# Separate completion signal for the last residual tile at the end of the FFN block

A Trainium2 kernel in raw Bass, reviewed for correctness before it was run.

## The reference

~~~python
import numpy as np
import jax
import jax.numpy as jnp
def _softmax(x, axis=-1):
    return jax.nn.softmax(x, axis=axis)
def _gelu(x):
    return jax.nn.gelu(x, approximate=True)
def _silu(x):
    return jax.nn.silu(x)
def _sigmoid(x):
    return jax.nn.sigmoid(x)
def _layernorm(x, axis=-1, eps=1e-05):
    m = jnp.mean(x, axis=axis, keepdims=True)
    v = jnp.var(x, axis=axis, keepdims=True)
    return (x - m) / jnp.sqrt(v + eps)
def _scatter_add(tgt, idx, src, axis=0):
    return tgt.at[idx].add(src)
def _segment_sum(src, seg, n):
    return jax.ops.segment_sum(src, seg, n)
kernel_name = 'mk_recurrent_d1_jaxref_r8_c43bff'
def setup_inputs(seed: int=0):
    np.random.seed(seed)
    _w = jnp.asarray
    def _L0_attn_setup():
        import jax, jax.numpy as jnp
        import numpy as np
        HIDDEN = 512
        HEAD_DIM = 128
        N_Q_HEADS = 32
        N_KV_HEADS = 8
        SLIDING_WINDOW = 128
        ROPE_THETA = 10000.0
        BATCH, SEQ = (1, 256)
        def _rope(t, pos):
            d = t.shape[-1]
            half = d // 2
            inv_freq = ROPE_THETA ** (-jnp.arange(half, dtype=jnp.float32) / half)
            ang = pos[:, None].astype(jnp.float32) * inv_freq[None, :]
            cos = jnp.cos(ang)[None, :, None, :]
            sin = jnp.sin(ang)[None, :, None, :]
            t1, t2 = (t[..., :half], t[..., half:])
            return jnp.concatenate([t1 * cos - t2 * sin, t1 * sin + t2 * cos], axis=-1)
        key = jax.random.key(seed)
        ks = jax.random.split(key, 5)
        w_scale = HIDDEN ** (-0.5)
        return {'x': jax.random.normal(ks[0], (BATCH, SEQ, HIDDEN), jnp.float32), 'wq': jax.random.normal(ks[1], (HIDDEN, N_Q_HEADS * HEAD_DIM), jnp.float32) * w_scale, 'wk': jax.random.normal(ks[2], (HIDDEN, N_KV_HEADS * HEAD_DIM), jnp.float32) * w_scale, 'wv': jax.random.normal(ks[3], (HIDDEN, N_KV_HEADS * HEAD_DIM), jnp.float32) * w_scale, 'wo': jax.random.normal(ks[4], (N_Q_HEADS * HEAD_DIM, HIDDEN), jnp.float32) * w_scale}
    _L0_attn_in = _L0_attn_setup()
    def _L0_ffn_setup():
        import jax, jax.numpy as jnp
        import numpy as np
        GROUP_SIZE = 128
        def dequantize(imatrix, scales, zeros, group_size, out_dtype):
            rs = jnp.repeat(scales, group_size, axis=0)
            rz = jnp.repeat(zeros, group_size, axis=0)
            return ((imatrix.astype(rs.dtype) - rz.astype(rs.dtype)) * rs).astype(out_dtype)
        key = jax.random.key(seed)
        ks = jax.random.split(key, 10)
        H, I, G = (512, 1792, GROUP_SIZE)
        B, S = (4, 256)
        x = jax.random.normal(ks[0], (B, S, H), dtype=jnp.float32)
        gate_w = jax.random.randint(ks[1], (H, I), 0, 16, dtype=jnp.int32)
        gate_z = jax.random.randint(ks[2], (H // G, I), 0, 16, dtype=jnp.int32)
        gate_s = jax.random.uniform(ks[3], (H // G, I), dtype=jnp.float32) * 0.01
        up_w = jax.random.randint(ks[4], (H, I), 0, 16, dtype=jnp.int32)
        up_z = jax.random.randint(ks[5], (H // G, I), 0, 16, dtype=jnp.int32)
        up_s = jax.random.uniform(ks[6], (H // G, I), dtype=jnp.float32) * 0.01
        down_w = jax.random.randint(ks[7], (I, H), 0, 16, dtype=jnp.int32)
        down_z = jax.random.randint(ks[8], (I // G, H), 0, 16, dtype=jnp.int32)
        down_s = jax.random.uniform(ks[9], (I // G, H), dtype=jnp.float32) * 0.01
        return {'x': x, 'gate_w': gate_w, 'gate_z': gate_z, 'gate_s': gate_s, 'up_w': up_w, 'up_z': up_z, 'up_s': up_s, 'down_w': down_w, 'down_z': down_z, 'down_s': down_s}
    _L0_ffn_in = _L0_ffn_setup()
    _d = {'L0_attn_x': _L0_attn_in['x'], 'L0_attn_wq': _L0_attn_in['wq'], 'L0_attn_wk': _L0_attn_in['wk'], 'L0_attn_wv': _L0_attn_in['wv'], 'L0_attn_wo': _L0_attn_in['wo'], 'L0_ffn_gate_w': _L0_ffn_in['gate_w'], 'L0_ffn_gate_z': _L0_ffn_in['gate_z'], 'L0_ffn_gate_s': _L0_ffn_in['gate_s'], 'L0_ffn_up_w': _L0_ffn_in['up_w'], 'L0_ffn_up_z': _L0_ffn_in['up_z'], 'L0_ffn_up_s': _L0_ffn_in['up_s'], 'L0_ffn_down_w': _L0_ffn_in['down_w'], 'L0_ffn_down_z': _L0_ffn_in['down_z'], 'L0_ffn_down_s': _L0_ffn_in['down_s']}
    _x0 = _d['L0_attn_x']
    _d['L0_attn_x'] = jax.random.normal(jax.random.fold_in(jax.random.key(seed), 1), (2, 512, 512), dtype=_x0.dtype)
    del _x0
    return _d
def reference(L0_attn_x, L0_attn_wq, L0_attn_wk, L0_attn_wv, L0_attn_wo, L0_ffn_gate_w, L0_ffn_gate_z, L0_ffn_gate_s, L0_ffn_up_w, L0_ffn_up_z, L0_ffn_up_s, L0_ffn_down_w, L0_ffn_down_z, L0_ffn_down_s):
    def _L0_attn_ref(x, wq, wk, wv, wo):
        import jax, jax.numpy as jnp
        import numpy as np
        HIDDEN = 512
        HEAD_DIM = 128
        N_Q_HEADS = 32
        N_KV_HEADS = 8
        SLIDING_WINDOW = 128
        ROPE_THETA = 10000.0
        BATCH, SEQ = (1, 256)
        def _rope(t, pos):
            d = t.shape[-1]
            half = d // 2
            inv_freq = ROPE_THETA ** (-jnp.arange(half, dtype=jnp.float32) / half)
            ang = pos[:, None].astype(jnp.float32) * inv_freq[None, :]
            cos = jnp.cos(ang)[None, :, None, :]
            sin = jnp.sin(ang)[None, :, None, :]
            t1, t2 = (t[..., :half], t[..., half:])
            return jnp.concatenate([t1 * cos - t2 * sin, t1 * sin + t2 * cos], axis=-1)
        B, S, _ = x.shape
        G = N_Q_HEADS // N_KV_HEADS
        sm_scale = HEAD_DIM ** (-0.5)
        q = (x @ wq).reshape(B, S, N_Q_HEADS, HEAD_DIM)
        k = (x @ wk).reshape(B, S, N_KV_HEADS, HEAD_DIM)
        v = (x @ wv).reshape(B, S, N_KV_HEADS, HEAD_DIM)
        pos = jnp.arange(S)
        q = _rope(q, pos)
        k = _rope(k, pos)
        qg = q.reshape(B, S, N_KV_HEADS, G, HEAD_DIM)
        scores = jnp.einsum('bqhgd,bshd->bhgqs', qg, k) * sm_scale
        i = pos[:, None]
        j = pos[None, :]
        allowed = (j <= i) & (j > i - SLIDING_WINDOW)
        neg = jnp.finfo(scores.dtype).min
        scores = jnp.where(allowed[None, None, None], scores, neg)
        attn = jax.nn.softmax(scores, axis=-1)
        out = jnp.einsum('bhgqs,bshd->bqhgd', attn, v).reshape(B, S, N_Q_HEADS * HEAD_DIM)
        return out @ wo
    def _L0_ffn_ref(x, gate_w, gate_z, gate_s, up_w, up_z, up_s, down_w, down_z, down_s):
        import jax, jax.numpy as jnp
        import numpy as np
        GROUP_SIZE = 128
        def dequantize(imatrix, scales, zeros, group_size, out_dtype):
            rs = jnp.repeat(scales, group_size, axis=0)
            rz = jnp.repeat(zeros, group_size, axis=0)
            return ((imatrix.astype(rs.dtype) - rz.astype(rs.dtype)) * rs).astype(out_dtype)
        dt = x.dtype
        gate_proj = dequantize(gate_w, gate_s, gate_z, GROUP_SIZE, dt)
        up_proj = dequantize(up_w, up_s, up_z, GROUP_SIZE, dt)
        down_proj = dequantize(down_w, down_s, down_z, GROUP_SIZE, dt)
        gate = jax.nn.silu(jnp.dot(x, gate_proj))
        up = jnp.dot(x, up_proj)
        return jnp.dot(gate * up, down_proj)
    x = L0_attn_x
    xn = _layernorm(x, axis=-1)
    s = _L0_attn_ref(xn, L0_attn_wq, L0_attn_wk, L0_attn_wv, L0_attn_wo)
    g = _silu(_L0_ffn_ref(xn, L0_ffn_gate_w, L0_ffn_gate_z, L0_ffn_gate_s, L0_ffn_up_w, L0_ffn_up_z, L0_ffn_up_s, L0_ffn_down_w, L0_ffn_down_z, L0_ffn_down_s))
    x = x + s * g
    return x
_drawn_inputs = setup_inputs
def setup_inputs(seed=0):
    import zlib
    import numpy as np
    out = dict(_drawn_inputs(seed))
    spreads = {}
    factors = {}
    for name, (base, spread) in spreads.items():
        noise = np.random.default_rng([zlib.crc32(name.encode()), seed]).standard_normal(out[name].shape)
        drawn = base * np.exp(spread * noise) if base else spread * noise
        out[name] = jnp.asarray(drawn.astype(out[name].dtype))
    for name, factor in factors.items():
        out[name] = (out[name] * factor).astype(out[name].dtype)
    return out
~~~

## The kernel before

This version passed the check below.

Parts that the change does not touch are left out, as marked.

~~~python
from contextlib import ExitStack
import numpy as np
import concourse.bass as bass
from concourse import mybir
F32 = mybir.dt.float32
F32R = mybir.dt.float32r
I32 = mybir.dt.int32
ALU = mybir.AluOpType
ACT = mybir.ActivationFunctionType
P = 128
BATCH, SEQ, HID = 2, 512, 512
TOK = BATCH * SEQ
KT = HID // P
TT = TOK // P
QB = SEQ // P
NKV, GQ = 8, 4
INTER = 1792
NI = INTER // P
PAIRS = NI // 2
EPS = 1e-5
MASKED = -3.0e38
def wait(eng, sem, count):
    if isinstance(count, int) and count <= 0:
        return
    eng.wait_ge(sem, count)
def three_passes(pe, out, stat, mov, first, last):
    pe.matmul(out, stat[1], mov[0], start=first, stop=False)
    pe.matmul(out, stat[0], mov[1], start=False, stop=False)
    return pe.matmul(out, stat[0], mov[0], start=False, stop=last)
class Shared:
    WORK = 11
    ROPE_AT = 9
    RING, DQ = 3, 2
    def __init__(self, nc, ctx):
        sb = lambda name, shape, dt=F32: ctx.enter_context(nc.sbuf_tensor(name, shape, dt))
        sem = lambda name: ctx.enter_context(nc.semaphore(name))
        self.ident = sb("ident_sb", [P, P])
        self.xt_hi = sb("xt_hi", [P, KT, TOK], F32R)
        self.xt_lo = sb("xt_lo", [P, KT, TOK], F32R)
        self.y = sb("y", [P, TT, HID])
        self.work = sb("work", [P, self.WORK, 512])
        self.w_hi = sb("w_hi", [P, 6, KT, P], F32R)
        self.w_lo = sb("w_lo", [P, 6, KT, P], F32R)
        self.ps = ctx.enter_context(nc.psum_tensor("ps", [P, 8, 512], F32))
        self.raw_in = [sem(f"ffn_raw_in{s}") for s in range(self.RING)]
        self.zero_off = sem("zero_off")
        self.scaled = sem("scaled")
        self.w_hi_done = sem("ffn_w_hi_done")
        self.w_split = sem("ffn_w_split")
        self.gu_ready = sem("gu_ready")
    def raw(self, s):
        w, z, sc = (self.work[:, 3 * s + i, :] for i in range(3))
        return w.bitcast(I32), z.bitcast(I32), sc
    def dq(self, q):
        return self.work[:, 3 * self.RING + q, :]
    def gate_up(self, pe, e, kind):
        ii, hf = ORDER[e]
        s, cols = FfnWeights.slot_of(kind, ii), slice(hf * 512, (hf + 1) * 512)
        for k in range(KT):
            last = three_passes(pe, self.ps[:, 2 * (e % 2) + kind, :], (self.w_hi[:, s, k, :], self.w_lo[:, s, k, :]),
                                (self.xt_hi[:, k, cols], self.xt_lo[:, k, cols]), k == 0, k == KT - 1)
        last.then_inc(self.gu_ready, 1)
GATE, UP, DOWN = 0, 1, 2
ORDER = [(0, 0), (0, 1), (1, 0), (1, 1)]
FIRST = [(GATE, 0), (UP, 0)]
IN_BODY = [(GATE, 1, 0), (UP, 1, 0), (DOWN, 0, 0), (GATE, 0, 1), (UP, 0, 1), (DOWN, 1, 0)]
IN_LAST = [(GATE, 1, 0), (UP, 1, 0), (DOWN, 0, 0), (DOWN, 1, 0)]
BESIDE = [(0,), (1,), (2, 3), (4, 5)]
BESIDE_LAST = [(0,), (1,), (2,), (3,)]
EARLY = 2
ZEROED = 4
class FfnWeights:
    def __init__(self, sh, weights):
        self.sh, self.weights = sh, weights
    @staticmethod
    def slot_of(kind, ii):
        return 4 + ii if kind == DOWN else 2 * ii + kind
    @staticmethod
    def index(n, at):
        return n * 6 + (2 + at)
    @staticmethod
    def piece(at):
        return FIRST[at + 2] if at < 0 else IN_BODY[at][:2]
    @staticmethod
    def ring_slot(at):
        return (2 + at) % Shared.RING
    def load(self, eng, n, at, kind, ii, pair):
        sh, s = self.sh, self.ring_slot(at)
        gate_w, gate_z, gate_s, up_w, up_z, up_s, down_w, down_z, down_s = self.weights
        to_w, to_z, to_s = sh.raw(s)
        wait(eng, sh.w_split, self.index(n, at) - sh.RING + 1)
        cols = bass.ds(pair * (2 * P) + ii * P, P)
        if kind == DOWN:
            row = bass.ds(pair * 2 + ii, 1)
            spread = lambda t: t[row, :].rearrange("a c -> (a c)").partition_broadcast(P)
            eng.dma_start(to_w, down_w[cols, :]).then_inc(sh.raw_in[s], 16)
            eng.dma_start(to_z, spread(down_z)).then_inc(sh.raw_in[s], 16)
            eng.dma_start(to_s, spread(down_s)).then_inc(sh.raw_in[s], 16)
        else:
            w, z, sc = (gate_w, gate_z, gate_s) if kind == GATE else (up_w, up_z, up_s)
            cut = lambda t: t.rearrange("p (k c) -> p k c", k=KT)
            eng.dma_start(cut(to_w), w[:, cols].rearrange("(k p) c -> p k c", p=P)).then_inc(sh.raw_in[s], 16)
            eng.dma_start(cut(to_z), z[:, cols].partition_broadcast(P)).then_inc(sh.raw_in[s], 16)
            eng.dma_start(cut(to_s), sc[:, cols].partition_broadcast(P)).then_inc(sh.raw_in[s], 16)
    def dequantise(self, dve, n, at):
        sh, s, q = self.sh, self.ring_slot(at), at % Shared.DQ
        k = self.index(n, at)
        w, z, sc = sh.raw(s)
        dve.wait_ge(sh.raw_in[s], (n * 2 + ((2 + at) // sh.RING + 1)) * 48)
        wait(dve, sh.w_split, k - sh.DQ + 1)
        dve.tensor_tensor(sh.dq(q), w, z, ALU.subtract).then_inc(sh.zero_off, 1)
        dve.wait_ge(sh.zero_off, k + 1)
        dve.tensor_tensor(sh.dq(q), sh.dq(q), sc, ALU.mult).then_inc(sh.scaled, 1)
    def target(self, kind, ii):
        flat = lambda w: w[:, self.slot_of(kind, ii), :, :].rearrange("p k c -> p (k c)")
        return flat(self.sh.w_hi), flat(self.sh.w_lo)
    def hi(self, act, n, at, kind, ii):
        act.wait_ge(self.sh.scaled, self.index(n, at) + 1)
        act.activation(self.target(kind, ii)[0], self.sh.dq(at % Shared.DQ), ACT.Copy).then_inc(self.sh.w_hi_done, 1)
    def lo(self, pool, n, at, kind, ii):
        hi, lo = self.target(kind, ii)
        pool.wait_ge(self.sh.w_hi_done, self.index(n, at) + 1)
        pool.tensor_tensor(lo, self.sh.dq(at % Shared.DQ), hi.bitcast(F32), ALU.subtract).then_inc(self.sh.w_split, 1)
def ffn_block(nc, sh, fw, x, out):
    gu_ready = sh.gu_ready
    with ExitStack() as ctx:
        sb = lambda name, shape, dt=F32: ctx.enter_context(nc.sbuf_tensor(name, shape, dt))
        sem = lambda name: ctx.enter_context(nc.semaphore(name))
        sil = sb("sil", [P, 2, 512])
        mid = sb("mid", [P, 2, 512])
        mid_hi = sb("mid_hi", [P, 2, TOK], F32R)
        mid_lo = sb("mid_lo", [P, 2, TOK], F32R)
        acc = sb("ffn_acc", [P, TT, HID])
        res = sb("res", [P, TT, HID])
        ps = sh.ps
        ps_down = ps[:, 4:8, :]
        gate_of = lambda t: ps[:, t % 4, :]
        silu_done = sem("silu_done")
        mid_done = sem("mid_done")
        mid_hi_done = sem("mid_hi_done")
        mid_split = sem("mid_split")
        down_ready = sem("down_ready")
        acc_done = sem("acc_done")
        res_in = sem("res_in")
        gate_done = sem("gate_done")
        gated = sem("gated")
        joined = sem("joined")
        stored = sem("stored")
        block = ctx.enter_context(nc.Block())
        def pieces(n, last, e):
            if last:
                return [(at, *IN_LAST[at]) for at in BESIDE_LAST[e]]
            return [(at, *IN_BODY[at]) for at in BESIDE[e] if not (first(n) and at < EARLY)]
        def first(n):
            return isinstance(n, int) and n == 0
        def over_pairs(eng, body):
            body(0, False)
            with eng.Fori(1, PAIRS - 1) as n:
                body(n, False)
            body(PAIRS - 1, True)
        @block.sync
        def _(sp):
            def body(n, last):
                for e in range(4):
                    for at, kind, ii, ahead in pieces(n, last, e):
                        fw.load(sp, n, at, kind, ii, n + ahead if ahead else n)
            over_pairs(sp, body)
            sp.dma_start(res[:, :, :], x.rearrange("(t p) h -> p t h", p=P)).then_inc(res_in, 16)
            for t in range(TT):
                sp.wait_ge(joined, t + 1)
                sp.dma_start(out[t * P:(t + 1) * P, :], res[:, t, :]).then_inc(stored, 16)
            sp.wait_ge(stored, 16 * TT)
        @block.tensor
        def _(pe):
            def gate_up(n, e):
                ii = ORDER[e][0]
                for kind in (GATE, UP):
                    wait(pe, sh.w_split, (fw.index(n, kind) if ii else fw.index(n, kind - 3)) + 1)
                    if kind == GATE:
                        wait(pe, silu_done, n * 4 + (e - 1))
                    else:
                        wait(pe, mid_done, n * 4 + (e - 1))
                    sh.gate_up(pe, e, kind)
            def down(after, t, last=False):
                pe.wait_ge(mid_split, after * 4 + (-1 if t < TT // 2 else 0))
                pe.wait_ge(sh.w_split, fw.index(after, -3 if last else -1) + 1)
                pe.wait_ge(acc_done, after * TT + (ZEROED - TT + t - 4 + 1))
                for ii in range(2):
                    done = three_passes(pe, ps_down[:, t % 4, :],
                                        (mid_hi[:, ii, t * P:(t + 1) * P], mid_lo[:, ii, t * P:(t + 1) * P]),
                                        fw.target(DOWN, ii), ii == 0, ii == 1)
                done.then_inc(down_ready, 1)
            def body(n, last):
                for e in range(2 if first(n) else 0, 4):
                    gate_up(n, e)
                    if e < 2:
                        for t in range(4 * e, 4 * e + 4):
                            down(n, t)
            over_pairs(pe, body)
            for t in range(TT):
                down(PAIRS, t, True)
        @block.scalar
        def _(act):
            def silu(n, e):
                act.wait_ge(gu_ready, n * 8 + (2 * e + 1))
                wait(act, mid_done, n * 4 + (e - 1))
                act.activation(sil[:, e % 2, :], ps[:, 2 * (e % 2) + GATE, :], ACT.Silu).then_inc(silu_done, 1)
            def hi_of_mid(n, e):
                ii, hf = ORDER[e]
                act.wait_ge(mid_done, n * 4 + (e + 1))
                if e < 2 and not first(n):
                    act.wait_ge(down_ready, n * TT - (TT - 4 * (e + 1)))
                act.activation(mid_hi[:, ii, hf * 512:(hf + 1) * 512], mid[:, e % 2, :], ACT.Copy).then_inc(mid_hi_done, 1)
            def body(n, last):
                for e in range(4):
                    split = pieces(n, last, e)
                    for at, kind, ii, _ahead in split[:1]:
                        fw.hi(act, n, at, kind, ii)
                    silu(n, e)
                    for at, kind, ii, _ahead in split[1:]:
                        fw.hi(act, n, at, kind, ii)
                    hi_of_mid(n, e)
            over_pairs(act, body)
            for t in range(TT):
                act.wait_ge(acc_done, ZEROED + TT * (PAIRS - 1) + t + 1)
                wait(act, gated, t - 3)
                act.activation(gate_of(t), acc[:, t, :], ACT.Silu).then_inc(gate_done, 1)
        @block.gpsimd
        def _(pool):
            def split_mid(n, e):
                ii, hf = ORDER[e]
                pool.wait_ge(mid_hi_done, n * 4 + (e + 1))
                cols = slice(hf * 512, (hf + 1) * 512)
                pool.tensor_tensor(mid_lo[:, ii, cols], mid[:, e % 2, :], mid_hi[:, ii, cols].bitcast(F32),
                                   ALU.subtract).then_inc(mid_split, 1)
            def body(n, last):
                for e in range(4):
                    for at, kind, ii, _ahead in pieces(n, last, e):
                        fw.lo(pool, n, at, kind, ii)
                    split_mid(n, e)
            for t in range(0, TT, TT // ZEROED):
                pool.memset(acc[:, t:t + TT // ZEROED, :], 0.0).then_inc(acc_done, 1)
            over_pairs(pool, body)
            for t in range(TT - 1):
                if t == 0:
                    pool.wait_ge(res_in, 16)
                pool.wait_ge(gated, t + 1)
                pool.tensor_tensor(res[:, t, :], acc[:, t, :], res[:, t, :], ALU.add).then_inc(joined, 1)
        @block.vector
        def _(dve):
            def middle(n, e):
                dve.wait_ge(gu_ready, n * 8 + (2 * e + 2))
                dve.wait_ge(silu_done, n * 4 + (e + 1))
                wait(dve, mid_split, n * 4 + (e - 1))
                dve.tensor_tensor(mid[:, e % 2, :], sil[:, e % 2, :], ps[:, 2 * (e % 2) + UP, :], ALU.mult).then_inc(mid_done, 1)
            def accumulate(after, t):
                dve.wait_ge(down_ready, after * TT + (t + 1 - TT))
                dve.tensor_tensor(acc[:, t, :], ps_down[:, t % 4, :], acc[:, t, :], ALU.add).then_inc(acc_done, 1)
            def gate(t):
                dve.wait_ge(gate_done, t + 1)
                dve.tensor_tensor(acc[:, t, :], gate_of(t), sh.y[:, t, :], ALU.mult).then_inc(gated, 1)
            def body(n, last):
                for e in range(4):
                    for at, _kind, _ii, _ahead in pieces(n, last, e):
                        fw.dequantise(dve, n, at)
                    middle(n, e)
                    if e < 2 and not first(n):
                        for t in range(4 * e, 4 * e + 4):
                            accumulate(n, t)
            dve.wait_ge(acc_done, ZEROED)
            over_pairs(dve, body)
            for t in range(TT):
                accumulate(PAIRS, t)
                if t >= 1:
                    gate(t - 1)
            gate(TT - 1)
            dve.wait_ge(gated, TT)
            dve.wait_ge(joined, TT - 1)
            dve.tensor_tensor(res[:, TT - 1, :], acc[:, TT - 1, :], res[:, TT - 1, :], ALU.add).then_inc(joined, 1)
def attention_block(nc, sh, fw, x, wq, wk, wv, wo, cos_in, sin_in, causal_in, keep_in, ident_in):
    K_, Q_, V_, WO_ = 0, 1, 5, 6
    NPIECE = 10
    RING = 5
    UNITS = NKV * BATCH
    ident, xt_hi, xt_lo, y, w_hi, w_lo = sh.ident, sh.xt_hi, sh.xt_lo, sh.y, sh.w_hi, sh.w_lo
    raw = [sh.work[:, s, :] for s in range(RING)]
    roped = sh.work[:, Shared.ROPE_AT:Shared.ROPE_AT + 2, :]
    xin = y
    PROJ = 7
    TURN = 6
    with ExitStack() as ctx:
        sb = lambda name, shape, dt=F32: ctx.enter_context(nc.sbuf_tensor(name, shape, dt))
        sem = lambda name: ctx.enter_context(nc.semaphore(name))
        q_hi = sb("q_hi", [P, 2, GQ, SEQ], F32R)
        q_lo = sb("q_lo", [P, 2, GQ, SEQ], F32R)
        v_t = sb("v_t", [P, SEQ])
        v_hi = sb("v_hi", [P, 2, QB, P], F32R)
        v_lo = sb("v_lo", [P, 2, QB, P], F32R)
        probs = sb("probs", [P, GQ, P])
        o_hi = sb("o_hi", [P, 2, GQ, P], F32R)
        o_lo = sb("o_lo", [P, 2, GQ, P], F32R)
        k_hi = sb("k_hi", [P, 2, SEQ], F32R)
        k_lo = sb("k_lo", [P, 2, SEQ], F32R)
        pt_hi = sb("pt_hi", [P, 2, GQ * P], F32R)
        pt_lo = sb("pt_lo", [P, 2, GQ * P], F32R)
        wo_hi = sb("wo_hi", [P, 2 * GQ * HID], F32R)
        wo_lo = sb("wo_lo", [P, 2 * GQ * HID], F32R)
        cos = sb("cos", [P, SEQ])
        sin = sb("sin", [P, SEQ])
        kept = sb("kept", [P, 2, GQ * P])
        causal = sb("causal_sb", [P, P])
        keep = sb("keep_sb", [P, 2, P])
        neg_max = sb("neg_max", [P, GQ])
        total = sb("total", [P, GQ])
        waited = sb("waited", [P, 1])
        preload = sb("preload", [P, 2])
        inv = sb("inv", [P, GQ])
        stats = sb("stats", [P, TT, 6])
        mv = sb("mv", [P, TT, 2])
        var, root, r0, r2, corr, rstd = (sb(name, [P, TT]) for name in ("var", "root", "r0", "r2", "corr", "rstd"))
        ps = sh.ps
        ps_proj = ps[:, 0:3, :]
        ps_pt = ps[:, 3, :]
        ps_score = ps[:, 4:6, :].rearrange("p a (h w c) -> p (a h) w c", h=2, w=2)
        ps_o = ps[:, 6, :]
        ps_y = ps[:, 7, :]
        x_in = [sem(f"x_in{t}") for t in range(TT)]
        ident_ld = sem("ident_ld")
        stat_done = sem("stat_done")
        var_done = sem("var_done")
        root_done = sem("root_done")
        newton = sem("newton")
        xn_done = sem("xn_done")
        turned = sem("turned")
        xt_hi_done = sem("xt_hi_done")
        xt_done = sem("xt_done")
        y_zeroed = sem("y_zeroed")
        table_in = sem("table_in")
        raw_in = [sem(f"att_raw_in{s}") for s in range(RING)]
        w_hi_done = sem("w_hi_done")
        w_split = sem("w_split")
        proj_ready = sem("proj_ready")
        proj_drained = sem("proj_drained")
        v_hi_done = sem("v_hi_done")
        sin_done = sem("sin_done")
        cos_done = sem("cos_done")
        rope_hi = sem("rope_hi")
        rope_split = sem("rope_split")
        scores_ready = sem("scores_ready")
        folded = sem("folded")
        max_done = sem("max_done")
        exp_done = sem("exp_done")
        inv_done = sem("inv_done")
        probs_ready = sem("probs_ready")
        pt_ready = sem("pt_ready")
        kept_done = sem("kept_done")
        pt_hi_done = sem("pt_hi_done")
        pt_split = sem("pt_split")
        o_ready = sem("o_ready")
        o_hi_done = sem("o_hi_done")
        o_split = sem("o_split")
        y_ready = sem("y_ready")
        y_added = sem("y_added")
        block = ctx.enter_context(nc.Block())
        def over_heads(eng, body):
            body(0, False)
            with eng.Fori(1, NKV - 1) as g:
                body(g, False)
            body(NKV - 1, True)
        def windows(j):
            return range(0 if j else 1, 2)
        def parts(unit, j):
            return unit * (2 * QB - 1) + (2 * j - 1 if j else 0)
        def load_weight(eng, g, p):
            s = p % RING
            wait(eng, w_split, g * NPIECE + (p - RING + 1))
            if p >= WO_:
                src = wo[bass.ds(g * (GQ * P) + (p - WO_) * P, P), :]
                dst = raw[s][:, :]
            else:
                w, col = (wk, g * P) if p == K_ else (wv, g * P) if p == V_ else (wq, g * (GQ * P) + (p - Q_) * P)
                src = w[:, bass.ds(col, P)].rearrange("(k p) c -> p k c", p=P)
                dst = raw[s][:, :].rearrange("p (k c) -> p k c", k=KT)
            eng.dma_start(dst, src).then_inc(raw_in[s], 16)
        def split_target(g, p):
            if p < WO_:
                flat = lambda w: w[:, p, :, :].rearrange("p k c -> p (k c)")
                return flat(w_hi), flat(w_lo)
            half = (g & 1) * (GQ * HID)
            at = bass.ds(half + (p - WO_) * HID, HID)
            return wo_hi[:, at], wo_lo[:, at]
        def weight_hi(act, g, p):
            act.wait_ge(raw_in[p % RING], g * 32 + (p // RING + 1) * 16)
            act.activation(split_target(g, p)[0], raw[p % RING][:, :], ACT.Copy).then_inc(w_hi_done, 1)
        def weight_lo(pool, g, p):
            pool.wait_ge(w_hi_done, g * NPIECE + (p + 1))
            hi, lo = split_target(g, p)
            pool.tensor_tensor(lo, raw[p % RING][:, :], hi.bitcast(F32), ALU.subtract).then_inc(w_split, 1)
        SPLIT_AT = {(0, 0): (0,), (0, 1): (1,), (0, 2): (2,), (0, 3): (3, 4), (1, 0): (5,), (1, 1): (6,),
                    (1, 2): (7, 8), (1, 3): (9,)}
        FFN_AT = {(0, 3): (-2,), (1, 0): (-1,), (1, 1): (0,), (1, 2): (1,)}
        BEFORE, AFTER = (1, 3, 5), (2, 4, None)
        BANK = ((0, 1, 2, 0, 1, 2, 0), (1, 2, 0, 1, 2, 0, 1))
        FREE = ((-1, 0, -2), (-2, -1, 0))
        bank = lambda b, k: ps_proj[:, BANK[b][k], :]
        GROUP = TT // 2
        @block.sync
        def _(sp):
            def load_x(tiles):
                for t in tiles:
                    sp.dma_start(xin[:, t, :], x[t * P:(t + 1) * P, :]).then_inc(x_in[t], 16)
            load_x(range(0, GROUP, 2))
            for p in range(2):
                load_weight(sp, 0, p)
            load_x(range(GROUP, TT, 2))
            sp.dma_start(cos[:, :], cos_in).then_inc(table_in, 16)
            sp.dma_start(sin[:, :], sin_in).then_inc(table_in, 16)
            sp.dma_start(causal[:, :], causal_in).then_inc(table_in, 16)
            sp.dma_start(keep[:, :, :], keep_in).then_inc(table_in, 16)
            for p in range(2, NPIECE):
                load_weight(sp, 0, p)
            def body(g, last):
                if not last:
                    for p in range(NPIECE):
                        load_weight(sp, g + 1, p)
            over_heads(sp, body)
            sp.wait_ge(w_split, NKV * NPIECE)
            for at in range(-2, EARLY):
                fw.load(sp, 0, at, *fw.piece(at), 0)
        @block.tensor
        def _(pe):
            def project(g, unit, b, k):
                wait(pe, w_split, g * NPIECE + (k + 1))
                wait(pe, proj_drained, unit * PROJ + (k - 2 if k >= 3 else FREE[b][k]))
                for t in range(KT):
                    cols = slice(b * SEQ, (b + 1) * SEQ)
                    last = three_passes(pe, bank(b, k), (w_hi[:, k, t, :], w_lo[:, k, t, :]),
                                        (xt_hi[:, t, cols], xt_lo[:, t, cols]), t == 0, t == KT - 1)
                last.then_inc(proj_ready, 1)
            def turn_v(unit, b):
                pe.wait_ge(proj_drained, unit * PROJ + TURN)
                for t in range(QB):
                    last = pe.transpose(bank(b, TURN)[:, t * P:(t + 1) * P], v_t[:, t * P:(t + 1) * P], ident[:, :])
                last.then_inc(proj_ready, 1)
            def scores(n, unit, b, j, heads=range(GQ)):
                wait(pe, exp_done, n * GQ)
                w0 = windows(j)[0]
                for h in heads:
                    wait(pe, rope_split, unit * 5 + (h + 2))
                    q = [t[:, b, h, j * P:(j + 1) * P] for t in (q_hi, q_lo)]
                    k = [t[:, b, (j - 1 + w0) * P:(j + 1) * P] for t in (k_hi, k_lo)]
                    last = three_passes(pe, ps_score[:, h, w0:2, :].rearrange("p w c -> p (w c)"), q, k, True, True)
                    if h == GQ - 1:
                        last.then_inc(scores_ready, 1)
            def turn_probs(n):
                for h in range(GQ):
                    pe.wait_ge(probs_ready, n * GQ + (h + 1))
                    last = pe.transpose(ps_pt[:, h * P:(h + 1) * P], probs[:, h, :], ident[:, :])
                last.then_inc(pt_ready, 1)
            def weigh_values(n, unit, b, j):
                pe.wait_ge(proj_drained, unit * PROJ + PROJ)
                wait(pe, o_split, n)
                for i, w in enumerate(windows(j)):
                    pe.wait_ge(pt_split, parts(unit, j) + (i + 1))
                    v = [t[:, b, j - 1 + w, :] for t in (v_hi, v_lo)]
                    last = three_passes(pe, ps_o[:, :], v, (pt_hi[:, w, :], pt_lo[:, w, :]), i == 0, w == 1)
                last.then_inc(o_ready, 1)
            def project_out(g, b, j):
                if (b, j) == (0, 0):
                    if isinstance(g, int) and g == 0:
                        return
                    owner = g + 1
                else:
                    owner = g
                    wait(pe, w_split, g * NPIECE + NPIECE)
                n = g * 8 + (4 * b + j)
                pe.wait_ge(o_split, n)
                wait(pe, y_added, n - 1)
                par = (j - 1) % 2
# ... lines 480 to 508 left out
            def body(g, last):
                for b in range(2):
                    unit = g * 2 + b
                    ahead = not (last and b == 1)
                    gn, un, bn = (g, g * 2 + 1, 1) if b == 0 else (g + 1, g * 2 + 2, 0)
                    for j in range(QB):
                        n = g * 8 + (4 * b + j)
# ... lines 516 to 537 left out
        def _(act):
            def rope_target(b, i):
                return (k_hi[:, b, :], k_lo[:, b, :]) if i == 0 else (q_hi[:, b, i - 1, :], q_lo[:, b, i - 1, :])
            def hi_of_roped(unit, b, i):
                act.wait_ge(proj_drained, unit * PROJ + (i + 1))
# ... lines 543 to 599 left out
            def body(g, last):
                for b in range(2):
                    ahead = not (last and b == 1)
                    unit = g * 2 + b
                    un, bn = (g * 2 + 1, 1) if b == 0 else (g * 2 + 2, 0)
                    for j in range(QB):
                        n = g * 8 + (4 * b + j)
# ... lines 607 to 624 left out
                        if not last:
                            for p in SPLIT_AT[b, j]:
                                if p < WO_:
                                    act.wait_ge(proj_ready, (g * 2 + 1) * PROJ + (p + 1))
                                else:
                                    wait(act, y_ready, g * 8)
                                weight_hi(act, g + 1, p)
# ... lines 632 to 634 left out
        def _(pool):
            def lo_of_roped(unit, b, i):
                pool.wait_ge(rope_hi, unit * 5 + (i + 1))
                hi, lo = (k_hi[:, b, :], k_lo[:, b, :]) if i == 0 else (q_hi[:, b, i - 1, :], q_lo[:, b, i - 1, :])
                pool.tensor_tensor(lo, roped[:, (5 * b + i) % 2, :], hi.bitcast(F32), ALU.subtract).then_inc(rope_split, 1)
            def lo_of_probs(unit, j):
# ... lines 641 to 653 left out
            def body(g, last):
                for b in range(2):
                    ahead = not (last and b == 1)
                    unit = g * 2 + b
                    un, bn = (g * 2 + 1, 1) if b == 0 else (g * 2 + 2, 0)
                    for j in range(QB):
                        lo_of_probs(unit, j)
# ... lines 661 to 674 left out
        def _(dve):
# ... lines 676 to 682 left out
            def variance(group):
                c = slice(group * GROUP, (group + 1) * GROUP)
                dve.wait_ge(var_done, GROUP * (group + 1) + group)
                dve.tensor_scalar(var[:, c], mv[:, c, 1], EPS, None, ALU.add).then_inc(var_done, 1)
            def normed(group):
                c = slice(group * GROUP, (group + 1) * GROUP)
# ... lines 689 to 695 left out
                dve.wait_ge(newton, done + 3)
                dve.tensor_scalar(r2[:, c], corr[:, c], -0.5, 1.5, ALU.mult, ALU.add).then_inc(newton, 1)
                dve.wait_ge(newton, done + 4)
                dve.tensor_tensor(rstd[:, c], r0[:, c], r2[:, c], ALU.mult).then_inc(newton, 1)
# ... lines 700 to 715 left out
            def rope(unit, b, i):
# ... lines 717 to 723 left out
                dve.wait_ge(cos_done, unit * 5 + (i + 1))
                dve.tensor_tensor(roped[:, par, :], at, roped[:, par, :], ALU.add).then_inc(proj_drained, 1)
            def fold_and_max(n, j):
                dve.wait_ge(scores_ready, n + 1)
# ... lines 728 to 730 left out
                if j:
                    dve.copy_predicated(own, over_h(causal[:, :]).bitcast(I32), ps_score[:, :, 0, :]).then_inc(folded, 1)
                else:
                    dve.tensor_tensor(own, own, over_h(causal[:, :]), ALU.add).then_inc(folded, 1)
                dve.wait_ge(folded, n + 1)
                dve.tensor_reduce(neg_max[:, :], own, mybir.AxisListType.X, ALU.max, negate=True).then_inc(max_done, 1)
# ... lines 737 to 749 left out
            def add_y(g, b, j):
# ... lines 751 to 756 left out
                if isinstance(g, int) and g == 0 and tile < TT - 1:
                    dve.tensor_copy(y[:, tile, :], ps_y).then_inc(y_added, 1)
                else:
                    dve.tensor_tensor(y[:, tile, :], ps_y, y[:, tile, :], ALU.add).then_inc(y_added, 1)
            statistics(range(0, GROUP))
            variance(0)
# ... lines 763 to 779 left out
            def body(g, last):
                for b in range(2):
                    ahead = not (last and b == 1)
                    unit = g * 2 + b
                    un, bn = (g * 2 + 1, 1) if b == 0 else (g * 2 + 2, 0)
                    for j in range(QB):
                        n = g * 8 + (4 * b + j)
# ... lines 787 to 833 left out
def kernel(**inputs):
# ... lines 835 to 839 left out
    aps = {name: nc.dram_tensor(name, a.shape, mybir.dt.from_np(a.dtype), kind="ExternalInput").ap()
           for name, a in arrays.items()}
    out = nc.dram_tensor("out", (BATCH, SEQ, HID), F32, kind="ExternalOutput").ap()
# ... lines 843 to 846 left out
~~~

## The change

The tail of the FFN block adds the gated result to the residual `x`: GpSimd does tiles 0 to 6 and VectorE does tile 7. This version stops VectorE from waiting for all seven GpSimd adds before it does its own. VectorE waits directly for the residual load and signals a new semaphore, `last_joined`. The store queue waits on that semaphore for the last tile and on `joined` for the others.

~~~diff
--- before.py
+++ after.py
@@ -143,8 +143,9 @@
         acc_done = sem("acc_done")
         res_in = sem("res_in")
         gate_done = sem("gate_done")
         gated = sem("gated")
+        last_joined = sem("last_joined")
         joined = sem("joined")
         stored = sem("stored")
         block = ctx.enter_context(nc.Block())
         def pieces(n, last, e):
@@ -166,9 +167,12 @@
                         fw.load(sp, n, at, kind, ii, n + ahead if ahead else n)
             over_pairs(sp, body)
             sp.dma_start(res[:, :, :], x.rearrange("(t p) h -> p t h", p=P)).then_inc(res_in, 16)
             for t in range(TT):
-                sp.wait_ge(joined, t + 1)
+                if t < TT - 1:
+                    sp.wait_ge(joined, t + 1)
+                else:
+                    sp.wait_ge(last_joined, 1)
                 sp.dma_start(out[t * P:(t + 1) * P, :], res[:, t, :]).then_inc(stored, 16)
             sp.wait_ge(stored, 16 * TT)
         @block.tensor
         def _(pe):
@@ -273,11 +277,11 @@
                 accumulate(PAIRS, t)
                 if t >= 1:
                     gate(t - 1)
             gate(TT - 1)
+            dve.wait_ge(res_in, 16)
             dve.wait_ge(gated, TT)
-            dve.wait_ge(joined, TT - 1)
-            dve.tensor_tensor(res[:, TT - 1, :], acc[:, TT - 1, :], res[:, TT - 1, :], ALU.add).then_inc(joined, 1)
+            dve.tensor_tensor(res[:, TT - 1, :], acc[:, TT - 1, :], res[:, TT - 1, :], ALU.add).then_inc(last_joined, 1)
 def attention_block(nc, sh, fw, x, wq, wk, wv, wo, cos_in, sin_in, causal_in, keep_in, ident_in):
     K_, Q_, V_, WO_ = 0, 1, 5, 6
     NPIECE = 10
     RING = 5
~~~

## The check

The check is the build for the chip, then a run in the instruction-level simulator with its race detector on. The run must end, and the outputs must be finite and agree with the reference within bounds. The ways it can end:

A. it passes
B. a data race: two accesses to the same memory (SBUF, PSUM or DRAM) that nothing orders, a PSUM bank conflict among them
C. a semaphore race: a wait that different increments can meet, or an increment or clear that is not ordered with a wait and can change what the wait sees
D. deadlock or hang: instructions wait on each other for ever, whether the build finds the cycle, the simulator stops, or the run times out
E. NaN or inf turns up in an output or on the way
F. wrong values: finite, but they differ from the reference by more than the check allows
G. a read of memory that was never written or still holds another tile's data, or an access out of bounds
H. the build refuses the kernel: no space, an operand or instruction that the hardware rules do not allow, or a check of the builder such as low-precision accumulation
I. the chip stops the program with an error

## The review, before the run

The change touches only the tail of `ffn_block`, so the review follows `res`, `acc`, `joined`, `last_joined`, `res_in` and `gated` there, with TT = 8.

**The dropped wait, and what it used to order.** `dve.wait_ge(joined, TT - 1)` did two jobs. It kept VectorE's increment of `joined` behind GpSimd's seven, so the count named definite tiles. It also carried the `res_in` wait to VectorE through GpSimd, which waits `pool.wait_ge(res_in, 16)` before its first add. Both jobs need replacements.

**Counts on `joined`.** GpSimd is now the only producer: `for t in range(TT - 1)` gives 7 increments in program order, each from a completed add. The sync queue waits `joined >= t + 1` for t = 0..6, so 1 to 7. No wait for 8 remains. Each threshold can be met only by the add of the tile it guards.

**Counts on `last_joined`.** There is one increment, from the VectorE add on tile 7, and one wait, `sp.wait_ge(last_joined, 1)`, just before the store of tile 7. The semaphore is created in the same `ExitStack` as its neighbours, before `nc.Block()`. One extra semaphore is no pressure, because the attention block holds many more than this one.

**Residual load against VectorE.** One DMA fills all of `res` and adds 16 to `res_in`. VectorE now has `dve.wait_ge(res_in, 16)` itself. The full count with a single DMA on the semaphore means all data has landed. This closes the read-after-write on `res[:, 7, :]` and the in-place write over it. GpSimd's wait on the same semaphore is unaffected, since a wait consumes nothing.

**`acc[:, 7, :]`.** `gate(TT - 1)` writes it on VectorE and increments `gated` to 8. `dve.wait_ge(gated, TT)` precedes the read, so the same-engine read-after-write has its semaphore. Only VectorE increments `gated`.

**New concurrency.** VectorE's add on tile 7 may now overlap GpSimd's adds on earlier tiles; the stores of earlier tiles could already be in flight beside it. GpSimd touches `res[:, t, :]` and `acc[:, t, :]` for t ≤ 6 only. Each store reads its own `res[:, t, :]`. Tile 7 is a disjoint 512-float stretch in each partition, so there is no shared byte. Contention for the shared SBUF port costs time only.

**Store of tile 7.** Its source is ordered by `last_joined`. The destination rows of `out` are disjoint per tile. The final `sp.wait_ge(stored, 16 * TT)` needs 128, and eight stores give 8 × 16.

**Deadlock.** VectorE now waits on nothing from GpSimd in the tail. GpSimd waits on `gated` 1..7, which VectorE has already raised on its way to 8. ScalarE waits `gated >= t - 3`, which VectorE's `gate(t - 4)` supplies. The residual DMA is issued after the weight loads and before any store wait, so `res_in` cannot depend on `joined`. No cycle appears.

**End of block.** VectorE can finish before GpSimd. The sync queue still observes all seven GpSimd increments, the VectorE increment and all stores before it ends.

**PSUM.** The final add uses SBUF operands only. `gate_of(t)` and `ps_down` keep their previous waits and different banks (0–3 and 4–7).

**Build, shapes and numerics.** The add has the same operands and shape as before, all starting at partition 0 in fp32. The order of arithmetic per element is unchanged.

The place that deserves the least trust is the pair of waits before the last VectorE add, because they replace a transitive ordering. The explicit `res_in` wait covers what was lost.

Chances: A 95%, B 1.5%, C 1.5%, D 1%, E 0.2%, F 0.3%, G 0.2%, H 0.2%, I 0.1%.

Forecast: A.

## The result

The version passed the check. It also gave the right result on a Trainium2 chip.

## An earlier try

An earlier version of this change failed with a data race:

~~~text
RaceCondition: Single-core race (core 0)
READ(res) without proper synchronization with prior op WRITE(res) that updates res_in to 16, but this READ only waited on res_in >= 0. The prior op is SDMA packets on HWDGE queue of SP (qSPDynamicHW) engines 0,1,2,3,4,5,6,7,8,9,10,11,12,13,14,15 (#214 on engine 0).
Prior Instruction I-4297 :  SP DMACopy out=[dt.float32@res_set:[[4096, 128], [512, 8], [1, 512]]] in=[dt.float32@L0_attn_x_set:[[512, 128], [65536, 8], [1, 512]]] queue=qSPDynamicHW mode=Copy oob_is_err=True cce_op=AluOpType.bypass single_packet=False ant_dge_precooked=True  update:S[res_in]+=16
Current Instruction I-5374 : DVE TensorTensor wait:S[gated]>=8 out=[dt.float32@res_set+3584:[[4096, 128], [1, 512]]] in=[dt.float32@ffn_acc_set+3584:[[4096, 128], [1, 512]], dt.float32@res_set+3584:[[4096, 128], [1, 512]]] op=AluOpType.add  update:S[last_joined]++1
~~~

From that version to this one:

~~~diff
--- before.py
+++ after.py
@@ -272,18 +272,19 @@
                         for t in range(4 * e, 4 * e + 4):
                             accumulate(n, t)
             dve.wait_ge(acc_done, ZEROED)
             over_pairs(dve, body)
             for t in range(TT):
                 accumulate(PAIRS, t)
                 if t >= 1:
                     gate(t - 1)
             gate(TT - 1)
+            dve.wait_ge(res_in, 16)
             dve.wait_ge(gated, TT)
             dve.tensor_tensor(res[:, TT - 1, :], acc[:, TT - 1, :], res[:, TT - 1, :], ALU.add).then_inc(last_joined, 1)
 def attention_block(nc, sh, fw, x, wq, wk, wv, wo, cos_in, sin_in, causal_in, keep_in, ident_in):
     K_, Q_, V_, WO_ = 0, 1, 5, 6
     NPIECE = 10
     RING = 5
     UNITS = NKV * BATCH
     ident, xt_hi, xt_lo, y, w_hi, w_lo = sh.ident, sh.xt_hi, sh.xt_lo, sh.y, sh.w_hi, sh.w_lo
     raw = [sh.work[:, s, :] for s in range(RING)]
~~~

## Which parts matter

Each of these was run through the same check:

- the change without its part at lines 170 to 170 (from `sp.wait_ge(joined, t + 1)`) of the kernel before: deadlocked ("DeadlockException: Deadlock detected! / simulate(): machine quiescent with 5 timeline(s) still parked — deadlock: /   core 0 I-4313: parked on SemWait { wait: SyncWait { sync_type: semaphore, id: 166, ant_name: Some("joined"), wait_mode: sem_ge_imm, wait_value: Some(8), wait_reg: None }, receive_overhead_ns: 0 }")
- the change without its part at lines 277 to 279 (from `dve.wait_ge(gated, TT)`) of the kernel before: deadlocked ("DeadlockException: Deadlock detected! / simulate(): machine quiescent with 5 timeline(s) still parked — deadlock: /   core 0 I-4313: parked on SemWait { wait: SyncWait { sync_type: semaphore, id: 165, ant_name: Some("last_joined"), wait_mode: sem_ge_imm, wait_value: Some(1), wait_reg: None }, receive_overhead_ns: 0 }")

## Why

The last VectorE add reads `res[:, 7, :]` and `acc[:, 7, :]` and writes `res[:, 7, :]` in place. TT is 8, so tile 7 is the last one. Three orderings have to hold around it.

**The residual load before the add.** One DMA on the sync queue fills all of `res` and adds 16 to `res_in`. In the kernel before, VectorE never waited on `res_in`. It waited `dve.wait_ge(joined, TT - 1)`, and GpSimd had passed `pool.wait_ge(res_in, 16)` ahead of its first add, so the load reached VectorE through GpSimd.

Removing the `joined` wait removes that chain. The earlier try did this without a replacement. The detector reported that the READ of `res` "only waited on res_in >= 0" against a DMA that updates `res_in` to 16. The only difference from that try to this version is `dve.wait_ge(res_in, 16)`, and this version passes. That pair of runs shows the line is what closes the race.

The report names unordered accesses, not a wrong number. Whether the earlier try would ever have read stale data is not shown.

**The gated product before the add.** `gate(TT - 1)` writes `acc[:, 7, :]` and brings `gated` to 8, and `dve.wait_ge(gated, TT)` precedes the read. The Trainium skill's page "VectorE: DVE Perf Modes" says that VectorE's pipeline drain does not make such a same-engine read safe. A version without this wait was not run.

**The adds before the stores.** GpSimd is now the only producer of `joined`, with seven increments in tile order. The sync queue waits for 1 to 7 on it, then for `last_joined` at 1. Each count can be reached in only one way.

The two ends of this signal must change together, as the runs with one part left out show:

- With the sync queue left as before, VectorE's last add raises `last_joined` at the end of its program. At the last trip of its store loop the sync queue waits for `joined` at 8, and only seven increments exist. The tool shows a timeline parked on `joined` with value 8.
- With VectorE's end left as before, its last add comes after the wait for `joined` at 7 and raises `joined` to 8. At the last trip of the store loop the sync queue waits for `last_joined` at 1, which nothing raises. The tool shows a timeline parked on `last_joined` with value 1.

In both runs no engine holds the increment back; it does not exist in the program.

A third slip is to drop the `joined` wait but let VectorE keep raising `joined`. Its increment could then stand in for one of GpSimd's, and a store could start before its tile was added. This was not run.

**Overlap.** VectorE on tile 7 can now run beside GpSimd on tiles 0 to 6; stores of earlier tiles could already be in flight beside it. Each touches its own `[:, t, :]` slice, so no byte is shared.

The evidence does not settle whether the change saves time, because no timing is shown. The deadlock messages count five parked timelines, but only one is printed for each run.

## On a chip

This version also gave the right result on a Trainium2 chip, so correctness was seen there as well as in the simulator. What the passes leave open is the time: the Trainium skill's page "SBUF — State Buffer" says a VectorE instruction with two SBUF inputs contends with a GpSimd instruction that reads SBUF, so the new overlap of the adds may be partly serialised. No timing is shown.

## The review in hindsight

The review was right. The deciding step was the statement that the dropped wait "did two jobs", above all that "It also carried the `res_in` wait to VectorE through GpSimd". It then matched each job to a line: `dve.wait_ge(res_in, 16)` for the load and `last_joined` for the count. The earlier try's race falls exactly on the second job, the load, and the pair of waits it named as least trusted contains the one line that separates the race from the pass.

The counts were also worked with numbers: seven increments of `joined` against waits of 1 to 7, and "No wait for 8 remains". The first run with a part left out parks on that wait for 8.

One argument was thin. "One extra semaphore is no pressure, because the attention block holds many more than this one" compares two blocks without counting the total. The version passed the check, the build included, so the conclusion stands.

## What to carry to other kernels

Before removing a wait on another engine, list everything that engine had itself done or waited for before its signal, a DMA load among them; the wait may be the only path by which the reader learned of it. Replace each lost ordering with a direct wait, as `dve.wait_ge(res_in, 16)` does here. When one producer moves to a new semaphore, recount every wait on the old one and change the consumer in the same edit, because moving either end alone deadlocked here.
